# First attention layer: value product packed four ways across PE columns, with softmax denominators moved from a ones column to a GpSimd running sum plus a ones matmul

A Trainium2 kernel in raw Bass, reviewed for correctness before it was run.

## The reference

~~~python
import numpy as np
import jax
import jax.numpy as jnp
def _softmax(x, axis=-1):
    return jax.nn.softmax(x, axis=axis)
def _gelu(x):
    return jax.nn.gelu(x, approximate=True)
def _silu(x):
    return jax.nn.silu(x)
def _sigmoid(x):
    return jax.nn.sigmoid(x)
def _layernorm(x, axis=-1, eps=1e-05):
    m = jnp.mean(x, axis=axis, keepdims=True)
    v = jnp.var(x, axis=axis, keepdims=True)
    return (x - m) / jnp.sqrt(v + eps)
def _scatter_add(tgt, idx, src, axis=0):
    return tgt.at[idx].add(src)
def _segment_sum(src, seg, n):
    return jax.ops.segment_sum(src, seg, n)
kernel_name = 'mk_conv_attn_hybrid_d2_conv_nchw128_r2_78ef41'
def setup_inputs(seed: int=0):
    np.random.seed(seed)
    _w = jnp.asarray
    def _rec_inputs():
        import jax
        import jax.numpy as jnp
        _gk = jax.random.key(seed)
        x = -0.0005207 + 1.001 * jax.random.normal(jax.random.fold_in(_gk, 1), (4, 64, 32, 32), jnp.float32)
        return x
    x = _rec_inputs()
    def _L0_conv_setup():
        import jax, jax.numpy as jnp
        import numpy as np
        B, C, H, W = (4, 64, 32, 32)
        MEDIA_C = 32
        key = jax.random.key(seed)
        ks = jax.random.split(key, 5)
        return {'x': jax.random.normal(ks[0], (B, C, H, W), dtype=jnp.float32), 'wq': jax.random.normal(ks[1], (MEDIA_C, C), dtype=jnp.float32) * (1.0 / np.sqrt(C)), 'wk': jax.random.normal(ks[2], (MEDIA_C, C), dtype=jnp.float32) * (1.0 / np.sqrt(C)), 'wv': jax.random.normal(ks[3], (MEDIA_C, C), dtype=jnp.float32) * (1.0 / np.sqrt(C)), 'wo': jax.random.normal(ks[4], (C, MEDIA_C), dtype=jnp.float32) * (1.0 / np.sqrt(MEDIA_C))}
    _L0_conv_all = _L0_conv_setup()
    _L0_conv_in = {k: v for k, v in _L0_conv_all.items() if k in ('wq', 'wk', 'wv', 'wo')}
    del _L0_conv_all
    def _L1_attn_setup():
        import jax, jax.numpy as jnp
        import numpy as np
        key = jax.random.key(seed)
        inputs = jax.random.normal(key, (4, 2048, 64), dtype=jnp.float32)
        return {'inputs': inputs}
    _L1_attn_all = _L1_attn_setup()
    _L1_attn_in = {k: v for k, v in _L1_attn_all.items() if k in ()}
    del _L1_attn_all
    def _L1_ffn_setup():
        import jax, jax.numpy as jnp
        import numpy as np
        B, N, D, C, E, K = (8, 4096, 64, 64, 8, 2)
        key = jax.random.key(seed)
        k0, k1, k2 = jax.random.split(key, 3)
        x = jax.random.normal(k0, (B, N, D), dtype=jnp.float32)
        router_w = jax.random.normal(k1, (D, E), dtype=jnp.float32) * 0.05
        router_b = jnp.zeros((E,), dtype=jnp.float32)
        expert_w = jax.random.normal(k2, (E, D, C), dtype=jnp.float32) * (1.0 / np.sqrt(D))
        expert_b = jnp.zeros((E, C), dtype=jnp.float32)
        return {'x': x, 'router_w': router_w, 'router_b': router_b, 'expert_w': expert_w, 'expert_b': expert_b}
    _L1_ffn_all = _L1_ffn_setup()
    _L1_ffn_in = {k: v for k, v in _L1_ffn_all.items() if k in ('router_w', 'router_b', 'expert_w', 'expert_b')}
    del _L1_ffn_all
    return {'x': x, 'L0_conv_wq': _L0_conv_in['wq'], 'L0_conv_wk': _L0_conv_in['wk'], 'L0_conv_wv': _L0_conv_in['wv'], 'L0_conv_wo': _L0_conv_in['wo'], 'L1_ffn_router_w': _L1_ffn_in['router_w'], 'L1_ffn_router_b': _L1_ffn_in['router_b'], 'L1_ffn_expert_w': _L1_ffn_in['expert_w'], 'L1_ffn_expert_b': _L1_ffn_in['expert_b']}
def reference(x, L0_conv_wq, L0_conv_wk, L0_conv_wv, L0_conv_wo, L1_ffn_router_w, L1_ffn_router_b, L1_ffn_expert_w, L1_ffn_expert_b):
    import jax
    import jax.numpy as jnp
    def _L0_conv_ref(x, wq, wk, wv, wo):
        import jax, jax.numpy as jnp
        import numpy as np
        B, C, H, W = (4, 64, 32, 32)
        MEDIA_C = 32
        b, c, h, w = x.shape
        n = h * w
        xf = x.reshape(b, c, n)
        q = jnp.einsum('mc,bcn->bmn', wq, xf)
        k = jnp.einsum('mc,bcn->bmn', wk, xf)
        v = jnp.einsum('mc,bcn->bmn', wv, xf)
        att = jnp.einsum('bmi,bmj->bij', k, q)
        att = jax.nn.softmax(att, axis=2)
        agg = jnp.einsum('bij,bmj->bmi', att, v)
        out = x + jnp.einsum('cm,bmn->bcn', wo, agg).reshape(b, c, h, w)
        return out
    def _L1_attn_ref(inputs):
        import jax, jax.numpy as jnp
        import numpy as np
        scores = jnp.einsum('bqd,bkd->bqk', inputs, inputs)
        weights = jax.nn.softmax(scores, axis=-1)
        out = jnp.einsum('bqk,bkd->bqd', weights, inputs)
        return out
    def _L1_ffn_ref(x, router_w, router_b, expert_w, expert_b):
        import jax, jax.numpy as jnp
        import numpy as np
        B, N, D, C, E, K = (8, 4096, 64, 64, 8, 2)
        router_probs = jax.nn.softmax(x @ router_w + router_b, axis=-1)
        top_p, top_i = jax.lax.top_k(router_probs, K)
        top_p = top_p / jnp.sum(top_p, axis=-1, keepdims=True)
        expert_out = jnp.einsum('bnd,edc->bnec', x, expert_w) + expert_b
        gathered = jnp.take_along_axis(expert_out, top_i[..., None], axis=2)
        return jnp.einsum('bnk,bnkc->bnc', top_p, gathered)
    def _gn(v, G=32, eps=1e-05):
        B_, C_, H_, W_ = v.shape
        g = v.reshape(B_, G, C_ // G, H_, W_)
        m = jnp.mean(g, axis=(2, 3, 4), keepdims=True)
        s = jnp.var(g, axis=(2, 3, 4), keepdims=True)
        return ((g - m) / jnp.sqrt(s + eps)).reshape(v.shape)
    def _ln_c(v, eps=1e-06):
        m = jnp.mean(v, axis=1, keepdims=True)
        s = jnp.var(v, axis=1, keepdims=True)
        return (v - m) / jnp.sqrt(s + eps)
    def _ln_t(v, eps=1e-05):
        m = jnp.mean(v, axis=-1, keepdims=True)
        s = jnp.var(v, axis=-1, keepdims=True)
        return (v - m) / jnp.sqrt(s + eps)
    def _to_tokens(v):
        B_, C_, H_, W_ = v.shape
        return v.reshape(B_, C_, H_ * W_).transpose(0, 2, 1)
    def _from_tokens(t, like):
        B_, C_, H_, W_ = like.shape
        return t.transpose(0, 2, 1).reshape(B_, C_, H_, W_)
    x = _L0_conv_ref(x, L0_conv_wq, L0_conv_wk, L0_conv_wv, L0_conv_wo)
    t = _to_tokens(x)
    t = t + _L1_attn_ref(_ln_t(t))
    t = t + _L1_ffn_ref(_ln_t(t), L1_ffn_router_w, L1_ffn_router_b, L1_ffn_expert_w, L1_ffn_expert_b)
    x = _from_tokens(t, x)
    return x
_drawn_inputs = setup_inputs
def setup_inputs(seed=0):
    import zlib
    import numpy as np
    out = dict(_drawn_inputs(seed))
    spreads = {'L1_ffn_router_b': (0.0, 0.1), 'L1_ffn_expert_b': (0.0, 0.274)}
    factors = {}
    for name, (base, spread) in spreads.items():
        noise = np.random.default_rng([zlib.crc32(name.encode()), seed]).standard_normal(out[name].shape)
        drawn = base * np.exp(spread * noise) if base else spread * noise
        out[name] = jnp.asarray(drawn.astype(out[name].dtype))
    for name, factor in factors.items():
        out[name] = (out[name] * factor).astype(out[name].dtype)
    return out
~~~

## The kernel before

This version passed the check below.

Parts that the change does not touch are left out, as marked.

~~~python
from contextlib import ExitStack
import concourse.bass as bass
from concourse import mybir
ALU = mybir.AluOpType
ACT = mybir.ActivationFunctionType
AX = mybir.AxisListType
F32 = mybir.dt.float32
F32R = mybir.dt.float32r
F16 = mybir.dt.float16
P = 128
B, C, N, M, E = 4, 64, 1024, 32, 8
CHUNK = 512
T = N // P
EPS = 1e-5
ONE = M
ROW = 3 * M
ROOT_C = float(C) ** 0.5
SHIFT = float(C) / 2
RING = 3
DEEP = 4
def per_tile(name, b):
    return [(f"{name}{t}", b) for t in range(T)]
HEAD = [("w3", 0), ("q", 0), ("k", 0), ("vx", 0)] + per_tile("mx", 0) + [("q", 1), ("k", 1), ("mr", 0)]
FIRST = [("st0", 0), ("st1", 0), ("mx0", 1), ("st2", 0), ("mx1", 1), ("st3", 0), ("mx2", 1), ("mx3", 1), ("st4", 0),
         ("mx4", 1), ("st5", 0), ("mx5", 1), ("st6", 0), ("mx6", 1), ("st7", 0), ("mx7", 1), ("vx", 1), ("mr", 1),
         ("po", 0)]
SECOND = [("st0", 1), ("st1", 1), ("st2", 1), ("q", 2), ("st3", 1), ("k", 2), ("st4", 1), ("vx", 2), ("st5", 1),
          ("uT", 0), ("mx0", 2), ("st6", 1), ("mx1", 2), ("st7", 1), ("mx2", 2)]
THIRD = [("s0", 0), ("mx3", 2), ("s1", 0), ("po", 1), ("mx4", 2), ("s2", 0), ("q", 3), ("s3", 0), ("mx5", 2),
         ("k", 3), ("s4", 0), ("mx6", 2), ("s5", 0), ("uT", 1), ("mx7", 2), ("s6", 0), ("vx", 3), ("s7", 0),
         ("mr", 2), ("mx0", 3), ("mx1", 3)]
FOURTH = [("st0", 2), ("st1", 2), ("mx2", 3), ("st2", 2), ("st3", 2), ("mx3", 3), ("st4", 2), ("st5", 2), ("wT", 0),
          ("st6", 2), ("st7", 2), ("rt", 0), ("mx4", 3)]
FIFTH = [("s0", 1), ("s1", 1), ("mx5", 3), ("po", 2), ("s2", 1), ("s3", 1), ("mx6", 3), ("s4", 1), ("e0", 0),
         ("s5", 1), ("uT", 2), ("mx7", 3), ("e1", 0), ("s6", 1), ("e2", 0), ("s7", 1), ("mr", 3), ("e3", 0)]
SIXTH = [("st0", 3), ("st1", 3), ("st2", 3), ("st3", 3), ("yT", 0), ("st4", 3), ("st5", 3), ("wT", 1), ("st6", 3),
         ("st7", 3), ("rt", 1)]
SEVENTH = [("s0", 2), ("s1", 2), ("po", 3), ("s2", 2), ("s3", 2), ("e0", 1), ("s4", 2), ("e1", 1), ("s5", 2),
           ("uT", 3), ("e2", 1), ("s6", 2), ("e3", 1), ("s7", 2)]
EIGHTH = [("s0", 3), ("s1", 3), ("s2", 3), ("s3", 3), ("yT", 1), ("s4", 3), ("s5", 3), ("wT", 2), ("s6", 3),
          ("rt", 2), ("s7", 3), ("e0", 2)]
TAIL = [("e1", 2), ("e2", 2), ("wT", 3), ("e3", 2), ("rt", 3), ("e0", 3), ("e1", 3), ("e2", 3), ("e3", 3)]
ORDER = HEAD + FIRST + SECOND + THIRD + FOURTH + FIFTH + SIXTH + SEVENTH + EIGHTH + TAIL
PLACE = {use: (n % RING, n) for n, use in enumerate(ORDER)}
def chunk(h):
    return slice(h * CHUNK, (h + 1) * CHUNK)
def col(tile):
    return (tile % 2) * CHUNK + (tile // 2) * P
def build(nc, x, wq, wk, wv, wo, rw, rb, ew, eb, out):
    ctx = ExitStack()
    with ctx:
        def sb(name, shape, dt=F32):
            return ctx.enter_context(nc.sbuf_tensor(name, shape, dt))
        def sem(name):
            return ctx.enter_context(nc.semaphore(name))
        def two(name, shape, dt=F32):
            return [sb(f"{name}_{n}", shape, dt) for n in range(2)]
        ident = sb("ident", [P, P])
        ident_h = sb("ident_h", [P, P], F16)
        ident_r = sb("ident_r", [P, P], F32R)
        filler = sb("filler", [P, CHUNK], F16)
        minus_half = sb("minus_half", [P, T])
        shift = sb("shift", [P, 1])
        ramp = sb("ramp", [P, T, E])
        w3 = sb("w3", [ROW, 2, C])
        wo4 = sb("wo4", [C, 4, M])
        w1 = sb("w1", [P, 2, 3, M], F32R)
        w2 = sb("w2", [P, 2, 3, M], F32R)
        vx1 = sb("vx1", [P, M + C], F32R)
        vx2 = sb("vx2", [P, M + C], F32R)
        wo_blk = sb("wo_blk", [P, 2, C + 1])
        e_in = sb("e_in", [P, E, C])
        e1 = sb("e1", [P, E * C], F32R)
        e2 = sb("e2", [P, E * C], F32R)
        r_in = sb("r_in", [P, E])
        r_blk = sb("r_blk", [P, 2, 2, E], F32R)
        rb_all = sb("rb_all", [P, E])
        eb_in = sb("eb_in", [T * E, C])
        eb_blk = sb("eb_blk", [T * E, T, C])
        tile_mask = sb("tile_mask", [T * E, T])
        xin = sb("xin", [P, B, N])
        xst = sb("xst", [P, N], F32R)
        qst = two("qst", [P, N], F32R)
        kst = two("kst", [P, N], F32R)
        val = two("val", [P, T, C])
        xt = two("xt", [P, T, C])
        tok1 = two("tok1", [P, T, C])
        u = two("u", [P, T, C])
        zst = two("zst", [P, N], F16)
        zsw = two("zsw", [P, N], F16)
        rsum2 = two("rsum2", [P, T])
        tok2 = two("tok2", [P, T, C])
        w_hi = two("w_hi", [P, CHUNK], F32R)
        w_lo = two("w_lo", [P, CHUNK], F32R)
        gate = two("gate", [P, 2 * T, E])
        ob = two("ob", [P, CHUNK])
        rowmax = sb("rowmax", [P, T])
        nmax = sb("nmax", [P, T, ROW + 2], F32R)
        prob1 = sb("prob1", [P, DEEP, N])
        prob2 = sb("prob2", [P, DEEP, N])
        agg = sb("agg", [P, CHUNK])
        rinv1 = sb("rinv1", [P, T])
        tdiv = sb("tdiv", [P, T, C])
        stats1 = sb("stats1", [P, T, 6])
        sm1 = sb("sm1", [P, 7, T])
        cen1 = sb("cen1", [P, T, C])
        uhl = sb("uhl", [P, T, 3, C], F16)
        rinv2 = sb("rinv2", [P, T])
        att2 = sb("att2", [P, CHUNK])
        odiv = sb("odiv", [P, T, C])
# ... lines 111 to 131 left out
        ring = ctx.enter_context(nc.psum_tensor("ring", [P, RING, 2, CHUNK], F32))
        acc1 = ctx.enter_context(nc.psum_tensor("acc1", [P, CHUNK], F32))
        acc2 = ctx.enter_context(nc.psum_tensor("acc2", [P, CHUNK], F32))
# ... lines 135 to 141 left out
        s_w3 = sem("w3_loaded")
        s_wol = sem("wo_loaded")
        s_ew = sem("experts_loaded")
        s_x = [sem(f"x_loaded{b}") for b in range(B)]
        s_wr1 = sem("weights_rounded")
        s_wts = sem("weights_split")
        s_woT = sem("wo_turned")
        s_wblk = sem("wo_blk_ready")
        s_er = sem("experts_rounded")
        s_es = sem("experts_split")
# ... lines 152 to 154 left out
        s_kr = sem("k_rounded")
        s_qk0 = sem("chunk_projected")
        s_qs = sem("q_split")
        s_ks = sem("k_split")
        s_vx = sem("v_and_x_ready")
        s_mx = sem("rowmax_ready")
        s_nm = sem("negmax_split")
        s_mrow = sem("maxrow_ready")
        s_p1 = sem("probs1_ready")
        s_av1 = sem("agg_summed")
        s_agg = sem("agg_ready")
        s_po = sem("projection_read")
        s_t1 = sem("tok1_step")
        s_tk1 = sem("tok1_ready")
        s_ln1 = sem("ln1_step")
        s_ve1 = sem("var1_ready")
        s_cen1 = sem("centered1_ready")
        s_rs1 = sem("rstd1_ready")
        s_un = sem("u_step")
# ... lines 174 to 218 left out
        def filled(engine, name, b):
            buf, n = PLACE[(name, b)]
            engine.wait_ge(s_fill, n + 1)
            return ring[:, buf]
        def flat(buf):
            return buf.rearrange("p a n -> p (a n)")
        class Steps:
            def __init__(self, engine, s, per_image, b):
# ... lines 227 to 233 left out
        block = ctx.enter_context(nc.Block())
        @block.sync
        def _(sp):
            def load_x(b):
                for h in range(2):
                    sp.dma_start(xin[h * C:(h + 1) * C, b, :], x[b].rearrange("c h w -> c (h w)")).then_inc(s_x[b], 16)
            load_x(0)
            for n, w in enumerate((wq, wk, wv)):
                sp.dma_start(w3[n * M:(n + 1) * M, :, :], w.unsqueeze(1).to_broadcast([M, 2, C])).then_inc(s_w3, 16)
            sp.wait_ge(s_const, 1)
            for h in range(2):
                sp.dma_start(wo4[:, 2 * h, :], wo).then_inc(s_wol, 16)
            load_x(1)
            for h in range(2):
                sp.dma_start(e_in[h * C:(h + 1) * C, :, :], ew.rearrange("e d c -> d e c")).then_inc(s_ew, 16)
                sp.dma_start(r_in[h * C:(h + 1) * C, :], rw).then_inc(s_ew, 16)
            sp.dma_start(rb_all[:, :], rb.rearrange("(a e) -> a e", a=1).to_broadcast([P, E])).then_inc(s_ew, 16)
            for t in range(T):
                sp.dma_start(eb_in[t * E:(t + 1) * E, :], eb).then_inc(s_ew, 16)
            for b in range(2, B):
                load_x(b)
            flat_out = out.rearrange("b c h w -> (b c) (h w)")
            for b in range(B - 1):
                sp.wait_ge(s_ob, b + 1)
                for h in range(2):
                    sp.dma_start(flat_out[b * C:(b + 1) * C, chunk(h)], ob[b % 2][h * C:(h + 1) * C, :]).then_inc(s_out[b % 2], 16)
            b = B - 1
            for half_sum in range(2):
                sp.wait_ge(s_ob, B + half_sum)
                lo, hi = half_sum * CHUNK // 2, (half_sum + 1) * CHUNK // 2
                for h in range(2):
                    sp.dma_start(flat_out[b * C:(b + 1) * C, h * CHUNK + lo:h * CHUNK + hi],
                                 ob[b % 2][h * C:(h + 1) * C, lo:hi]).then_inc(s_out[b % 2], 16)
            sp.wait_ge(s_out[0], 2 * 32)
            sp.wait_ge(s_out[1], 3 * 32)
        @block.gpsimd
        def _(pool):
            pool.memset(wo4[:, :, :], 0.0).then_inc(s_const, 1)
            pool.memset(ident[:, :], 0.0).then_inc(s_pool, 1)
            pool.wait_ge(s_pool, 1)
            pool.affine_select(out=ident[:, :], in_=ident[:, :], compare_op=ALU.not_equal, fill=1.0, base=0,
                               pattern=[[-1, P]], channel_multiplier=1).then_inc(s_const, 1)
            pool.memset(nmax[:, :, :].bitcast(F32), 0.0)
            for home in range(2):
                pool.memset(val[home][:, :, M + 1:C], 0.0)
                pool.memset(val[home][:, :, ONE:ONE + 1], 1.0).then_inc(s_pool, 1)
            pool.wait_ge(s_pool, 3)
            pool.memset(qst[0][ROW:ROW + 2, :].bitcast(F32), 1.0).then_inc(s_pool, 1)
            pool.wait_ge(s_pool, 4)
            pool.memset(qst[1][ROW:ROW + 2, :].bitcast(F32), 1.0).then_inc(s_const, 1)
            pool.wait_ge(s_const, 3)
            pool.memset(wo_blk[:, :, :], 0.0).then_inc(s_const, 1)
            pool.memset(minus_half[:, :], -0.5)
            pool.memset(r_blk[:, :, :, :].bitcast(F32), 0.0)
            for home in range(2):
                pool.memset(gate[home][:, T:2 * T, :], 0.0)
            for e in range(E):
                pool.memset(ramp[:, :, e:e + 1], float(E - e))
            pool.memset(tile_mask[:, :], 1.0).then_inc(s_pool, 1)
            pool.wait_ge(s_pool, 5)
            pool.affine_select(out=tile_mask[:, :], in_=tile_mask[:, :], compare_op=ALU.is_ge, fill=0.0, base=0,
                               pattern=[[-E, T]], channel_multiplier=1).then_inc(s_pool, 1)
            pool.wait_ge(s_pool, 6)
            pool.affine_select(out=tile_mask[:, :], in_=tile_mask[:, :], compare_op=ALU.is_ge, fill=0.0, base=E - 1,
                               pattern=[[E, T]], channel_multiplier=-1).then_inc(s_const, 1)
            def rstd(b, s_ve, s_rs, sm):
                pool.wait_ge(s_ve, b + 1)
                pool.tensor_tensor(sm[:, 3, :], sm[:, 2, :], minus_half[:, :], ALU.pow).then_inc(s_rs, 1)
                pool.wait_ge(s_rs, b + 1)
            def split_x(b):
                pool.wait_ge(s_xr, b + 2)
                first = xst[C:P, :]
                pool.tensor_tensor(first, xin[C:P, b, :], first.bitcast(F32), ALU.subtract).then_inc(s_xs, 1)
                pool.wait_ge(s_xs, b + 2)
            def sum_pair(b, g):
                pool.wait_ge(s_prod, (T // 2) * b + g + 1)
                p = prod[:, g]
                pool.tensor_tensor(half[:, :, :, :], p[:, 0:E // 2], p[:, E // 2:E], ALU.add).then_inc(s_half, 1)
                pool.wait_ge(s_half, (T // 2) * b + g + 1)
                pool.tensor_tensor(quart[:, :, :, :], half[:, 0:E // 4], half[:, E // 4:E // 2], ALU.add).then_inc(s_tree, 1)
                pool.wait_ge(s_tree, ((T // 2) * b + g) * 2 + 1)
                pool.tensor_tensor(ysum[:, 2 * g:2 * g + 2, :], quart[:, 0], quart[:, 1], ALU.add).then_inc(s_tree, 1)
                pool.wait_ge(s_tree, ((T // 2) * b + g) * 2 + 2)
            def residual(b):
                pool.tensor_tensor(yres[:, :, :], ysum[:, :, :], tok2[b % 2][:, :, :], ALU.add).then_inc(s_pool, 1)
                pool.wait_ge(s_pool, 7 + b)
                pool.wait_ge(s_gbs, b + 1)
                if b:
                    pool.wait_ge(s_ob, b)
                pool.tensor_tensor(y[:, :, :], yres[:, :, :], ybias[:, :, :], ALU.add).then_inc(s_y, 1)
            def experts(b):
                for g in range(T // 2):
                    sum_pair(b, g)
                residual(b)
            pool.wait_ge(s_const, 5)
            split_x(1)
            split_x(2)
            rstd(0, s_ve1, s_rs1, sm1)
            split_x(3)
            rstd(1, s_ve1, s_rs1, sm1)
            rstd(0, s_ve2, s_rs2, sm2)
            rstd(2, s_ve1, s_rs1, sm1)
            experts(0)
            rstd(1, s_ve2, s_rs2, sm2)
            rstd(3, s_ve1, s_rs1, sm1)
            experts(1)
            rstd(2, s_ve2, s_rs2, sm2)
            rstd(3, s_ve2, s_rs2, sm2)
            pool.wait_ge(s_w, B)
            for b, pairs in ((2, (1, 2, 3)), (3, (0, 1, 2))):
                for n, g in enumerate(pairs):
                    pool.wait_ge(s_prod, (T // 2) * b + g + 1)
                    pool.tensor_tensor(prod[:, g, 0:E // 2], prod[:, g, 0:E // 2], prod[:, g, E // 2:E],
                                       ALU.add).then_inc(s_half, 1)
        @block.tensor
        def _(pe):
            taken = iter(range(len(ORDER)))
            def take(name, b):
                buf, n = PLACE[(name, b)]
                assert n == next(taken), (name, b)
                if n >= RING:
                    pe.wait_ge(*release(*ORDER[n - RING]))
                return ring[:, buf]
            def project_qk(name, b):
                which = "qk".index(name)
# ... lines 359 to 388 left out
            def max_row(b):
                buf = take("mr", b)
                pe.wait_ge(s_nm, 2 * (b + 1))
                for tile in range(T):
                    c = col(tile)
                    mm = pe.matmul(flat(buf)[0:ROW + 2, c:c + P], nmax[:, tile, :], ident_r[:, :], start=True, stop=True)
                mm.then_inc(s_fill, 1)
            def scores1(b, j):
                buf = take(f"st{j}", b)
                if j == 0:
                    pe.wait_ge(s_mrow, 2 * (b + 1))
                home = b % 2
                for h in range(2):
                    mm = pe.matmul(buf[:, h, :], qst[home][0:ROW + 2, col(j):col(j) + P],
                                   kst[home][0:ROW + 2, h * CHUNK:(h + 1) * CHUNK], start=True, stop=True)
                mm.then_inc(s_fill, 1)
            def weigh(acc, stationary, prob, j, s_p, s_sum, b):
                pe.wait_ge(s_p, T * b + j + 1)
                for h in range(2):
                    mm = pe.matmul(acc[h * C:(h + 1) * C, :], stationary[:, j, :], prob[:, j % DEEP, h * CHUNK:(h + 1) * CHUNK],
                                   start=(j == 0), stop=(j == T - 1))
                if j == T - 1:
                    mm.then_inc(s_sum, 1)
            def weigh1(b, j):
                if j == 0 and b:
                    pe.wait_ge(s_agg, b)
                if j == 0 and b == 3:
                    pe.wait_ge(s_gbs, 1)
                weigh(acc1, val[b % 2], prob1, j, s_p1, s_av1, b)
            def weigh2(b, j):
                if j == 0 and b == 0:
                    pe.wait_ge(s_wblk, 2)
                if j == 0 and b in (1, 2):
                    pe.wait_ge(s_oT, b)
                if j == 0 and b == 3:
                    pe.wait_ge(s_gbs, 2)
                weigh(sum2[b], u[b % 2], prob2, j, s_p2, s_av2, b)
            def weigh_pair1(b, j):
                weigh1(b, j)
                weigh1(b, j + 1)
            def weigh_pair2(b, j):
                weigh2(b, j)
                weigh2(b, j + 1)
            def project_out(b):
                buf = take("po", b)
                pe.wait_ge(s_agg, b + 1)
                if b == 0:
                    pe.wait_ge(s_wblk, 2)
                for t in range(4):
                    o = (t % 2) * 2 * (C + 1)
                    mm = pe.matmul(buf[:, t // 2, o:o + 2 * (C + 1)], agg[:, t * P:(t + 1) * P],
                                   wo_blk[:, :, :].rearrange("p h c -> p (h c)"), start=True, stop=True)
                mm.then_inc(s_fill, 1)
            def u_transposed(b):
                buf = take("uT", b)
                pe.wait_ge(s_uh, b + 1)
                pe.wait_ge(s_u, b + 1)
                for which in (1, 0):
                    for tile in range(T):
                        c = col(tile)
                        mm = pe.transpose(buf[:, which, :].bitcast(F16)[:, c:c + P],
# ... lines 450 to 453 left out
            def scores2(b, j):
# ... lines 455 to 459 left out
                for h in range(2):
                    pe.matmul(buf[:, h, :], z, straight[:, h * CHUNK:(h + 1) * CHUNK], start=True, stop=False)
                    mm = pe.matmul(buf[:, h, :], z, swapped[:, h * CHUNK:(h + 1) * CHUNK], start=False, stop=True)
                mm.then_inc(s_fill, 1)
# ... lines 464 to 508 left out
            def expert_bias(b):
                pe.wait_ge(s_gt, b + 1)
                pe.matmul(gates_at[b][:, :], gate_t[:, :], eb_blk[:, :, :].rearrange("p t c -> p (t c)"),
                          start=True, stop=True).then_inc(s_gb, 1)
            def start_sums(b, tiles, bank):
                for t in tiles:
                    pe.matmul(bank[:, t % len(tiles) * P:(t % len(tiles) + 1) * P],
# ... lines 516 to 521 left out
            def add_experts(b, t, n, where, last):
                for e in range(n):
                    mm = pe.matmul(where, prod[:, t, e].rearrange("p h c -> p (h c)"), ident[:, :],
                                   start=False, stop=(last and e == n - 1))
                mm.then_inc(s_sums, 1)
            def keep_clock(n, bank=acc1):
                for _ in range(n):
                    pe.matmul(bank[:, :], filler[:, 0:P], filler[:, :], start=True, stop=True)
            pe.wait_ge(s_filler, 1)
            keep_clock(9)
            buf = take("w3", 0)
            pe.wait_ge(s_const, 2)
            pe.wait_ge(s_w3, 3 * 16)
            pe.transpose(buf[:, 0, 0:ROW], w3[:, :, :].rearrange("p a c -> p (a c)"), ident[0:ROW, 0:ROW]).then_inc(s_fill, 1)
            keep_clock(2)
            pe.wait_ge(s_wts, 3)
            project_qk("q", 0)
            project_qk("k", 0)
            project_v(0)
            for tile in range(T):
                max_scores(0, tile)
                if tile >= RING - 1:
                    keep_clock(2)
            pe.wait_ge(s_wol, 2 * 16)
            pe.transpose(acc2[:, 0:C], wo4[:, :, :].rearrange("p a m -> p (a m)"), ident[0:C, 0:C]).then_inc(s_woT, 1)
            project_qk("q", 1)
            project_qk("k", 1)
            keep_clock(3)
            max_row(0)
            keep_clock(3)
            scores1(0, 0)
            scores1(0, 1)
            max_scores(1, 0)
# ... lines 555 to 748 left out
        def _(act):
# ... lines 750 to 752 left out
            def round_q(b):
                act.activation(qst[b % 2][0:ROW, :], flat(filled(act, "q", b))[0:ROW, :], ACT.Copy).then_inc(s_qr, 1)
            def round_k(b):
                act.activation(kst[b % 2][0:ROW, :], flat(filled(act, "k", b))[0:ROW, :], ACT.Copy).then_inc(s_kr, 1)
            def values(b):
                buf = filled(act, "vx", b)
                b4 = buf[:, :, 0:4 * (M + C)].rearrange("p a (t c) -> p a t c", c=M + C)
                act.activation(val[b % 2][:, :, 0:M].rearrange("p (a t) c -> p a t c", a=2), b4[:, :, :, 0:M],
                               ACT.Copy).then_inc(s_vx, 1)
                if b >= 2:
                    act.wait_ge(s_tk1, b - 1)
                act.activation(xt[b % 2][:, :, :].rearrange("p (a t) c -> p a t c", a=2), b4[:, :, :, M:M + C],
                               ACT.Copy).then_inc(s_vx, 1)
            def max_row(b):
                buf = filled(act, "mr", b)
                act.activation(kst[b % 2][ROW:ROW + 2, 0:CHUNK], buf[ROW:ROW + 2, 0, :], ACT.Copy).then_inc(s_mrow, 1)
            def exp1(b, j):
                act.activation(prob1[:, j % DEEP, :], flat(filled(act, f"st{j}", b)), ACT.Exp).then_inc(s_p1, 1)
            def exp2(b, j):
                act.activation(prob2[:, j % DEEP, :], flat(filled(act, f"s{j}", b)), ACT.Exp, bias=shift[:, :],
                               accum_out=rsum2[b % 2][:, j:j + 1]).then_inc(s_p2, 1)
            def copy_agg(b):
                act.wait_ge(s_av1, b + 1)
                act.activation(agg[:, :], acc1[:, :], ACT.Copy).then_inc(s_agg, 1)
            def copy_att2(b):
                act.wait_ge(s_av2, b + 1)
                act.activation(att2[:, :], sum2[b][:, :], ACT.Copy).then_inc(s_att2, 1)
# ... lines 780 to 810 left out
            act.activation(vx1[:, 0:M], buf[:, 0, 2 * M:3 * M], ACT.Copy).then_inc(s_wr1, 1)
            for name, dst, s_rounded in (("q", qst[0], s_qr), ("k", kst[0], s_kr)):
                k, used = PLACE[(name, 0)]
                for h in range(2):
                    if h == 0:
                        act.wait_ge(s_qk0, 1 if name == "q" else 2)
                    else:
                        act.wait_ge(s_fill, used + 1)
                    act.activation(dst[0:ROW, chunk(h)], ring[0:ROW, k, h, :], ACT.Copy).then_inc(s_rounded, 1)
            act.wait_ge(s_const, 3)
            values(0)
            round_x(1)
            round_q(1)
            round_k(1)
            max_row(0)
            for j in range(4):
                exp1(0, j)
            act.wait_ge(s_ew, (5 + T) * 16)
            act.activation(e1[:, :], e_in[:, :, :].rearrange("p e c -> p (e c)"), ACT.Copy).then_inc(s_er, 1)
            act.wait_ge(s_const, 5)
            for h in range(2):
                rows = slice(h * C, (h + 1) * C)
# ... lines 833 to 929 left out
            act.wait_ge(s_sums, 4)
            act.activation(ob[0][:, :], acc1[:, :], ACT.Copy).then_inc(s_ob, 1)
            copy_gates(3)
            b = B - 1
            act.wait_ge(s_out[b % 2], 32)
            act.wait_ge(s_sums, 6)
            act.activation(ob[b % 2][:, 0:CHUNK // 2], acc1[:, 0:CHUNK // 2], ACT.Copy).then_inc(s_ob, 1)
            act.wait_ge(s_sums, 8)
            act.activation(ob[b % 2][:, CHUNK // 2:CHUNK], acc2[:, 0:CHUNK // 2], ACT.Copy).then_inc(s_ob, 1)
        @block.vector
        def _(dve):
# ... lines 941 to 950 left out
            def row_max(b, tile):
                dve.tensor_reduce(rowmax[:, tile:tile + 1], flat(filled(dve, f"mx{tile}", b)), AX.X, ALU.max).then_inc(s_mx, 1)
            def negate_max(b):
                dve.wait_ge(s_mx, T * (b + 1))
                hi = nmax[:, :, ROW:ROW + 1]
                rm = rowmax[:, :].unsqueeze(2)
                dve.tensor_scalar(hi, rm, -1.0, None, ALU.mult).then_inc(s_nm, 1)
                dve.wait_ge(s_nm, 2 * b + 1)
                dve.scalar_tensor_tensor(out=nmax[:, :, ROW + 1:ROW + 2], in0=rm, scalar=-1.0, in1=hi.bitcast(F32),
                                         op0=ALU.mult, op1=ALU.subtract).then_inc(s_nm, 1)
            def max_row(b):
                buf = filled(dve, "mr", b)
                dve.tensor_copy(kst[b % 2][ROW:ROW + 2, CHUNK:N], buf[ROW:ROW + 2, 1, :]).then_inc(s_mrow, 1)
            def tokens1(b):
                buf = filled(dve, "po", b)
                po = buf[:, :, 0:4 * (C + 1)].rearrange("p a (t c) -> p a t c", c=C + 1)
                r4 = rinv1[:, :].rearrange("p (a t) -> p a t", a=2).unsqueeze(3)
                dve.reciprocal(r4, po[:, :, :, C:C + 1]).then_inc(s_t1, 1)
                dve.wait_ge(s_t1, b + 1)
                dve.tensor_tensor(tdiv[:, :, :].rearrange("p (a t) c -> p a t c", a=2), po[:, :, :, 0:C],
                                  r4.to_broadcast([P, 2, 4, C]), ALU.mult).then_inc(s_po, 1)
                dve.wait_ge(s_po, b + 1)
                dve.wait_ge(s_vx, 2 * b + 2)
                dve.tensor_tensor(tok1[b % 2][:, :, :], tdiv[:, :, :], xt[b % 2][:, :, :], ALU.add).then_inc(s_tk1, 1)
            def norm_stats(tok, s_tok, stats, sm, cen, s_ln, s_ve, s_cen, b):
                dve.wait_ge(s_tok, b + 1)
                ln = Steps(dve, s_ln, 3, b)
                for tile in range(T):
                    last = dve.bn_stats(stats[:, tile, :], tok[:, tile, :])
                ln.then(last)
                mean_e, var_e, mean_o, var_o = (stats[:, :, k] for k in (1, 2, 4, 5))
                dve.tensor_tensor(sm[:, 0, :], mean_e, mean_o, ALU.subtract)
                dve.scalar_tensor_tensor(out=sm[:, 4, :], in0=var_e, scalar=C * EPS, in1=var_o, op0=ALU.add, op1=ALU.add)
                ln.then(dve.tensor_tensor(sm[:, 1, :], mean_e, mean_o, ALU.add))
                dve.scalar_tensor_tensor(out=sm[:, 5, :], in0=sm[:, 0, :], scalar=C / 4.0, in1=sm[:, 0, :],
                                         op0=ALU.mult, op1=ALU.mult)
                ln.then(dve.tensor_scalar(sm[:, 6, :], sm[:, 1, :], -ROOT_C / 2, None, ALU.mult))
                ln.end()
                dve.tensor_tensor(sm[:, 2, :], sm[:, 4, :], sm[:, 5, :], ALU.add).then_inc(s_ve, 1)
                dve.scalar_tensor_tensor(out=cen[:, :, :], in0=tok[:, :, :], scalar=ROOT_C, in1=wide(sm[:, 6, :], C),
                                         op0=ALU.mult, op1=ALU.add).then_inc(s_cen, 1)
            def stats_of_1(b):
                norm_stats(tok1[b % 2], s_tk1, stats1, sm1, cen1, s_ln1, s_ve1, s_cen1, b)
            def stats_of_2(b):
                norm_stats(tok2[b % 2], s_tk2, stats2, sm2, cen2, s_ln2, s_ve2, s_cen2, b)
            def normalize1(b):
                own = u[b % 2]
                dve.wait_ge(s_cen1, b + 1)
                dve.wait_ge(s_rs1, b + 1)
                dve.tensor_tensor(own[:, :, :], cen1[:, :, :], wide(sm1[:, 3, :], C), ALU.mult).then_inc(s_un, 1)
                dve.wait_ge(s_un, b + 1)
                dve.tensor_copy(uhl[:, :, 0, :], own[:, :, :]).then_inc(s_uh1, 1)
# ... lines 1003 to 1007 left out
            def tokens2(b):
                if b < B - 1:
                    dve.wait_ge(s_p2, T * (b + 1))
                    dve.reciprocal(rinv2[:, :], rsum2[b % 2][:, :]).then_inc(s_t2, 1)
                dve.wait_ge(s_t2, b + 1)
                dve.wait_ge(s_o, b + 1)
                dve.tensor_tensor(odiv[:, :, :], sum2[b][:, :].rearrange("p (t c) -> p t c", c=C), wide(rinv2[:, :], C),
                                  ALU.mult).then_inc(s_oT, 1)
                dve.wait_ge(s_oT, b + 1)
                if b >= 2:
                    dve.wait_ge(s_y, b - 1)
                dve.tensor_tensor(tok2[b % 2][:, :, :], odiv[:, :, :], tok1[b % 2][:, :, :], ALU.add).then_inc(s_tk2, 1)
            def normalize2(b):
                dve.wait_ge(s_cen2, b + 1)
                dve.wait_ge(s_rs2, b + 1)
                dve.tensor_tensor(wn[:, :, :], cen2[:, :, :], wide(sm2[:, 3, :], C), ALU.mult).then_inc(s_w, 1)
            def split_w(b):
                buf, _ = PLACE[("wT", b)]
# ... lines 1026 to 1028 left out
            def top2(b):
# ... lines 1030 to 1032 left out
                dve.tensor_tensor(lg_1[:, :, :], parts[:, :, 0, :],
                                  rb_all[:, :].unsqueeze(1).to_broadcast([P, T, E]), ALU.add).then_inc(s_lg1, 1)
                dve.wait_ge(s_lg1, b + 1)
                dve.tensor_tensor(lg[:, :, :], parts[:, :, 1, :], lg_1[:, :, :], ALU.add).then_inc(s_lg, 1)
                dve.wait_ge(s_lg, b + 1)
                top = Steps(dve, s_top, 9, b)
# ... lines 1039 to 1060 left out
                top.end()
                dve.tensor_tensor(own[:, 0:T, :], pick1[:, :, :], pick2[:, :, :], ALU.add).then_inc(s_gate, 1)
            def weigh_experts(b, g):
                buf = filled(dve, f"e{g}", b)
# ... lines 1065 to 1071 left out
                dve.tensor_tensor(prod[:, g].rearrange("p e h c -> p h e c"), buf.rearrange("p h (e c) -> p h e c", c=C),
                                  gates, ALU.mult).then_inc(s_prod, 1)
            dve.memset(filler[:, :], 1.0).then_inc(s_filler, 1)
            dve.wait_ge(s_const, 2)
            dve.tensor_copy(ident_r[:, :], ident[:, :])
            dve.tensor_tensor(vx1[:, M:M + C], ident[:, 0:C], ident[:, C:P], ALU.add).then_inc(s_wts, 1)
            dve.memset(shift[:, :], -SHIFT).then_inc(s_shift, 1)
            def split_x0(h):
# ... lines 1080 to 1084 left out
            dve.wait_ge(s_wr1, 4)
            dve.tensor_tensor(w2[:, :, :, :], buf[:, 0, 0:2 * M].rearrange("p (a m) -> p a m", a=2).unsqueeze(2)
                              .to_broadcast([P, 2, 3, M]), w1[:, :, :, :].bitcast(F32), ALU.subtract).then_inc(s_wts, 1)
            dve.memset(vx2[:, M:M + C].bitcast(F32), 0.0)
            dve.tensor_tensor(vx2[:, 0:M], buf[:, 0, 2 * M:3 * M], vx1[:, 0:M].bitcast(F32), ALU.subtract).then_inc(s_wts, 1)
            split_x0(1)
            for name, dst, rows, s_rounded, s_split in (("q", qst[0], slice(M, 2 * M), s_qr, s_qs),
                                                        ("k", kst[0], slice(2 * M, 3 * M), s_kr, s_ks)):
                k, _ = PLACE[(name, 0)]
# ... lines 1094 to 1096 left out
                    dve.tensor_tensor(lo, ring[rows, k, h, :], lo.bitcast(F32), ALU.subtract).then_inc(s_split, 1)
            for tile in range(T):
                row_max(0, tile)
            dve.wait_ge(s_const, 4)
            negate_max(0)
            split_q(1)
            max_row(0)
            split_k(1)
            dve.wait_ge(s_woT, 1)
            for h in range(2):
                dve.memset(wo_blk[h * C + ONE:h * C + ONE + 1, h, C:C + 1], 1.0)
                dve.tensor_copy(wo_blk[h * C:(h + 1) * C, h, 0:C], acc2[h * C:(h + 1) * C, 0:C]).then_inc(s_wblk, 1)
            for tile in range(T):
                row_max(1, tile)
            negate_max(1)
            dve.wait_ge(s_er, 3)
            dve.tensor_tensor(e2[:, :], e_in[:, :, :].rearrange("p e c -> p (e c)"), e1[:, :].bitcast(F32),
                              ALU.subtract).then_inc(s_es, 1)
            for h in range(2):
                rows = slice(h * C, (h + 1) * C)
                dve.tensor_tensor(r_blk[rows, h, 1, :], r_in[rows, :], r_blk[rows, h, 0, :].bitcast(F32),
                                  ALU.subtract).then_inc(s_es, 1)
            dve.wait_ge(s_const, 5)
            dve.tensor_tensor(eb_blk[:, :, :], eb_in[:, :].unsqueeze(1).to_broadcast([T * E, T, C]),
                              tile_mask[:, :].unsqueeze(2).to_broadcast([T * E, T, C]), ALU.mult).then_inc(s_es, 1)
            dve.tensor_copy(ident_h[:, :], ident[:, :])
            max_row(1)
# ... lines 1124 to 1186 left out
            dve.wait_ge(s_p2, T * B)
            dve.reciprocal(rinv2[:, :], rsum2[1][:, :]).then_inc(s_t2, 1)
            weigh_experts(2, 0)
            tokens2(3)
# ... lines 1191 to 1200 left out
            dve.wait_ge(s_prod, (T // 2) * B)
            dve.tensor_tensor(prod[:, g, 0:E // 2], prod[:, g, 0:E // 2], prod[:, g, E // 2:E], ALU.add).then_inc(s_tail_v, 1)
            dve.wait_ge(s_tail_v, 1)
            dve.tensor_tensor(prod[:, g, 0:E // 4], prod[:, g, 0:E // 4], prod[:, g, E // 4:E // 2],
                              ALU.add).then_inc(s_tail_v, 1)
_INS = ["x", "L0_conv_wq", "L0_conv_wk", "L0_conv_wv", "L0_conv_wo", "L1_ffn_router_w", "L1_ffn_router_b",
        "L1_ffn_expert_w", "L1_ffn_expert_b"]
def kernel(**inputs):
# ... lines 1209 to 1214 left out
    for name in _INS:
        a = _np.ascontiguousarray(inputs[name])
        arrays[f"in_{name}"] = a
        args.append(nc.dram_tensor(f"in_{name}", a.shape, _mybir.dt.from_np(a.dtype), kind="ExternalInput").ap())
    shape = inputs["x"].shape
    args.append(nc.dram_tensor("out_0", shape, _mybir.dt.float32, kind="ExternalOutput").ap())
# ... lines 1221 to 1223 left out
~~~

## The change

The change removes the padding from the first attention's value product. `val` keeps only its 32 real columns, and each probability tile is multiplied in four 32-column PE tiles that cover the four token quarters. The softmax denominators no longer ride along as a ones column. GpSimd adds tiles 0 to 6 into `psum`, and PE sums `psum` and the last tile over partitions with a `ones` matmul into the other half of `acc1`. The output projection becomes block-diagonal over four quarters, and `pick` extracts the denominators of the four quarters.

~~~diff
--- before.py
+++ after.py
@@ -17,8 +17,9 @@
 ROOT_C = float(C) ** 0.5
 SHIFT = float(C) / 2
 RING = 3
 DEEP = 4
+QUARTER = N // 4
 def per_tile(name, b):
     return [(f"{name}{t}", b) for t in range(T)]
 HEAD = [("w3", 0), ("q", 0), ("k", 0), ("vx", 0)] + per_tile("mx", 0) + [("q", 1), ("k", 1), ("mr", 0)]
 FIRST = [("st0", 0), ("st1", 0), ("mx0", 1), ("st2", 0), ("mx1", 1), ("st3", 0), ("mx2", 1), ("mx3", 1), ("st4", 0),
@@ -63,13 +64,15 @@
         shift = sb("shift", [P, 1])
         ramp = sb("ramp", [P, T, E])
         w3 = sb("w3", [ROW, 2, C])
         wo4 = sb("wo4", [C, 4, M])
+        ones = sb("ones", [P, M])
         w1 = sb("w1", [P, 2, 3, M], F32R)
         w2 = sb("w2", [P, 2, 3, M], F32R)
         vx1 = sb("vx1", [P, M + C], F32R)
         vx2 = sb("vx2", [P, M + C], F32R)
-        wo_blk = sb("wo_blk", [P, 2, C + 1])
+        wo_blk = sb("wo_blk", [P, 4, C])
+        pick = sb("pick", [P, 4])
         e_in = sb("e_in", [P, E, C])
         e1 = sb("e1", [P, E * C], F32R)
         e2 = sb("e2", [P, E * C], F32R)
         r_in = sb("r_in", [P, E])
@@ -81,9 +84,9 @@
         xin = sb("xin", [P, B, N])
         xst = sb("xst", [P, N], F32R)
         qst = two("qst", [P, N], F32R)
         kst = two("kst", [P, N], F32R)
-        val = two("val", [P, T, C])
+        val = two("val", [P, T, M])
         xt = two("xt", [P, T, C])
         tok1 = two("tok1", [P, T, C])
         u = two("u", [P, T, C])
         zst = two("zst", [P, N], F16)
@@ -97,8 +100,9 @@
         rowmax = sb("rowmax", [P, T])
         nmax = sb("nmax", [P, T, ROW + 2], F32R)
         prob1 = sb("prob1", [P, DEEP, N])
         prob2 = sb("prob2", [P, DEEP, N])
+        psum = sb("psum", [P, N])
         agg = sb("agg", [P, CHUNK])
         rinv1 = sb("rinv1", [P, T])
         tdiv = sb("tdiv", [P, T, C])
         stats1 = sb("stats1", [P, T, 6])
@@ -160,8 +164,9 @@
         s_mx = sem("rowmax_ready")
         s_nm = sem("negmax_split")
         s_mrow = sem("maxrow_ready")
         s_p1 = sem("probs1_ready")
+        s_ps = sem("probs1_added")
         s_av1 = sem("agg_summed")
         s_agg = sem("agg_ready")
         s_po = sem("projection_read")
         s_t1 = sem("tok1_step")
@@ -239,11 +244,9 @@
                     sp.dma_start(xin[h * C:(h + 1) * C, b, :], x[b].rearrange("c h w -> c (h w)")).then_inc(s_x[b], 16)
             load_x(0)
             for n, w in enumerate((wq, wk, wv)):
                 sp.dma_start(w3[n * M:(n + 1) * M, :, :], w.unsqueeze(1).to_broadcast([M, 2, C])).then_inc(s_w3, 16)
-            sp.wait_ge(s_const, 1)
-            for h in range(2):
-                sp.dma_start(wo4[:, 2 * h, :], wo).then_inc(s_wol, 16)
+            sp.dma_start(wo4[:, :, :], wo.unsqueeze(1).to_broadcast([C, 4, M])).then_inc(s_wol, 16)
             load_x(1)
             for h in range(2):
                 sp.dma_start(e_in[h * C:(h + 1) * C, :, :], ew.rearrange("e d c -> d e c")).then_inc(s_ew, 16)
                 sp.dma_start(r_in[h * C:(h + 1) * C, :], rw).then_inc(s_ew, 16)
@@ -267,34 +270,32 @@
             sp.wait_ge(s_out[0], 2 * 32)
             sp.wait_ge(s_out[1], 3 * 32)
         @block.gpsimd
         def _(pool):
-            pool.memset(wo4[:, :, :], 0.0).then_inc(s_const, 1)
+            pool.memset(ones[:, :], 1.0).then_inc(s_const, 1)
             pool.memset(ident[:, :], 0.0).then_inc(s_pool, 1)
             pool.wait_ge(s_pool, 1)
             pool.affine_select(out=ident[:, :], in_=ident[:, :], compare_op=ALU.not_equal, fill=1.0, base=0,
                                pattern=[[-1, P]], channel_multiplier=1).then_inc(s_const, 1)
-            pool.memset(nmax[:, :, :].bitcast(F32), 0.0)
-            for home in range(2):
-                pool.memset(val[home][:, :, M + 1:C], 0.0)
-                pool.memset(val[home][:, :, ONE:ONE + 1], 1.0).then_inc(s_pool, 1)
+            pool.memset(nmax[:, :, :].bitcast(F32), 0.0).then_inc(s_pool, 1)
+            pool.wait_ge(s_pool, 2)
+            pool.memset(qst[0][ROW:ROW + 2, :].bitcast(F32), 1.0).then_inc(s_pool, 1)
             pool.wait_ge(s_pool, 3)
-            pool.memset(qst[0][ROW:ROW + 2, :].bitcast(F32), 1.0).then_inc(s_pool, 1)
-            pool.wait_ge(s_pool, 4)
             pool.memset(qst[1][ROW:ROW + 2, :].bitcast(F32), 1.0).then_inc(s_const, 1)
             pool.wait_ge(s_const, 3)
+            pool.memset(pick[:, :], 0.0)
             pool.memset(wo_blk[:, :, :], 0.0).then_inc(s_const, 1)
             pool.memset(minus_half[:, :], -0.5)
             pool.memset(r_blk[:, :, :, :].bitcast(F32), 0.0)
             for home in range(2):
                 pool.memset(gate[home][:, T:2 * T, :], 0.0)
             for e in range(E):
                 pool.memset(ramp[:, :, e:e + 1], float(E - e))
             pool.memset(tile_mask[:, :], 1.0).then_inc(s_pool, 1)
-            pool.wait_ge(s_pool, 5)
+            pool.wait_ge(s_pool, 4)
             pool.affine_select(out=tile_mask[:, :], in_=tile_mask[:, :], compare_op=ALU.is_ge, fill=0.0, base=0,
                                pattern=[[-E, T]], channel_multiplier=1).then_inc(s_pool, 1)
-            pool.wait_ge(s_pool, 6)
+            pool.wait_ge(s_pool, 5)
             pool.affine_select(out=tile_mask[:, :], in_=tile_mask[:, :], compare_op=ALU.is_ge, fill=0.0, base=E - 1,
                                pattern=[[E, T]], channel_multiplier=-1).then_inc(s_const, 1)
             def rstd(b, s_ve, s_rs, sm):
                 pool.wait_ge(s_ve, b + 1)
@@ -315,27 +316,45 @@
                 pool.tensor_tensor(ysum[:, 2 * g:2 * g + 2, :], quart[:, 0], quart[:, 1], ALU.add).then_inc(s_tree, 1)
                 pool.wait_ge(s_tree, ((T // 2) * b + g) * 2 + 2)
             def residual(b):
                 pool.tensor_tensor(yres[:, :, :], ysum[:, :, :], tok2[b % 2][:, :, :], ALU.add).then_inc(s_pool, 1)
-                pool.wait_ge(s_pool, 7 + b)
+                pool.wait_ge(s_pool, 6 + b)
                 pool.wait_ge(s_gbs, b + 1)
                 if b:
                     pool.wait_ge(s_ob, b)
                 pool.tensor_tensor(y[:, :, :], yres[:, :, :], ybias[:, :, :], ALU.add).then_inc(s_y, 1)
             def experts(b):
                 for g in range(T // 2):
                     sum_pair(b, g)
                 residual(b)
+            def add_probs(b, tiles):
+                for j in tiles:
+                    pool.wait_ge(s_p1, T * b + j + 1)
+                    if j == 1:
+                        if b:
+                            pool.wait_ge(s_av1, b)
+                        pool.tensor_tensor(psum[:, :], prob1[:, 0, :], prob1[:, 1, :], ALU.add).then_inc(s_ps, 1)
+                    else:
+                        pool.wait_ge(s_ps, (T - 2) * b + j - 1)
+                        pool.tensor_tensor(psum[:, :], psum[:, :], prob1[:, j % DEEP, :], ALU.add).then_inc(s_ps, 1)
             pool.wait_ge(s_const, 5)
             split_x(1)
+            add_probs(0, range(1, T - 1))
             split_x(2)
+            add_probs(1, range(1, 3))
             rstd(0, s_ve1, s_rs1, sm1)
+            add_probs(1, range(3, 5))
             split_x(3)
+            add_probs(1, range(5, T - 1))
             rstd(1, s_ve1, s_rs1, sm1)
+            add_probs(2, range(1, 3))
             rstd(0, s_ve2, s_rs2, sm2)
+            add_probs(2, range(3, T - 1))
             rstd(2, s_ve1, s_rs1, sm1)
             experts(0)
+            add_probs(3, range(1, 3))
             rstd(1, s_ve2, s_rs2, sm2)
+            add_probs(3, range(3, T - 1))
             rstd(3, s_ve1, s_rs1, sm1)
             experts(1)
             rstd(2, s_ve2, s_rs2, sm2)
             rstd(3, s_ve2, s_rs2, sm2)
@@ -408,37 +427,54 @@
                     mm = pe.matmul(acc[h * C:(h + 1) * C, :], stationary[:, j, :], prob[:, j % DEEP, h * CHUNK:(h + 1) * CHUNK],
                                    start=(j == 0), stop=(j == T - 1))
                 if j == T - 1:
                     mm.then_inc(s_sum, 1)
+            def quarter(prob, q):
+                return prob.rearrange("p (h q n) -> p q h n", h=2, q=4)[:, q]
             def weigh1(b, j):
                 if j == 0 and b:
                     pe.wait_ge(s_agg, b)
                 if j == 0 and b == 3:
                     pe.wait_ge(s_gbs, 1)
-                weigh(acc1, val[b % 2], prob1, j, s_p1, s_av1, b)
+                pe.wait_ge(s_p1, T * b + j + 1)
+                for q in range(4):
+                    pe.matmul(acc1[q * M:(q + 1) * M, 0:QUARTER], val[b % 2][:, j, :],
+                              quarter(prob1[:, j % DEEP, :], q), start=(j == 0), stop=False)
+            def sum_probs(b):
+                for q in range(4):
+                    pe.matmul(acc1[q * M:(q + 1) * M, QUARTER:2 * QUARTER], ones[:, :],
+                              quarter(prob1[:, (T - 1) % DEEP, :], q), start=False, stop=False)
+                pe.wait_ge(s_ps, (T - 2) * (b + 1))
+                for q in range(4):
+                    mm = pe.matmul(acc1[q * M:(q + 1) * M, QUARTER:2 * QUARTER], ones[:, :], quarter(psum[:, :], q),
+                                   start=False, stop=True)
+                mm.then_inc(s_av1, 1)
             def weigh2(b, j):
                 if j == 0 and b == 0:
-                    pe.wait_ge(s_wblk, 2)
+                    pe.wait_ge(s_wblk, 4)
                 if j == 0 and b in (1, 2):
                     pe.wait_ge(s_oT, b)
                 if j == 0 and b == 3:
                     pe.wait_ge(s_gbs, 2)
                 weigh(sum2[b], u[b % 2], prob2, j, s_p2, s_av2, b)
             def weigh_pair1(b, j):
                 weigh1(b, j)
                 weigh1(b, j + 1)
+                if j + 1 == T - 1:
+                    sum_probs(b)
             def weigh_pair2(b, j):
                 weigh2(b, j)
                 weigh2(b, j + 1)
             def project_out(b):
                 buf = take("po", b)
                 pe.wait_ge(s_agg, b + 1)
                 if b == 0:
-                    pe.wait_ge(s_wblk, 2)
-                for t in range(4):
-                    o = (t % 2) * 2 * (C + 1)
-                    mm = pe.matmul(buf[:, t // 2, o:o + 2 * (C + 1)], agg[:, t * P:(t + 1) * P],
-                                   wo_blk[:, :, :].rearrange("p h c -> p (h c)"), start=True, stop=True)
+                    pe.wait_ge(s_wblk, 4)
+                for h in range(2):
+                    pe.matmul(buf[:, h, 0:4 * C], agg[:, h * P:(h + 1) * P], wo_blk[:, :, :].rearrange("p q c -> p (q c)"),
+                              start=True, stop=True)
+                    mm = pe.matmul(buf[:, h, 4 * C:4 * C + 4], agg[:, QUARTER + h * P:QUARTER + (h + 1) * P], pick[:, :],
+                                   start=True, stop=True)
                 mm.then_inc(s_fill, 1)
             def u_transposed(b):
                 buf = take("uT", b)
                 pe.wait_ge(s_uh, b + 1)
@@ -541,9 +577,9 @@
             for tile in range(T):
                 max_scores(0, tile)
                 if tile >= RING - 1:
                     keep_clock(2)
-            pe.wait_ge(s_wol, 2 * 16)
+            pe.wait_ge(s_wol, 16)
             pe.transpose(acc2[:, 0:C], wo4[:, :, :].rearrange("p a m -> p (a m)"), ident[0:C, 0:C]).then_inc(s_woT, 1)
             project_qk("q", 1)
             project_qk("k", 1)
             keep_clock(3)
@@ -766,8 +802,12 @@
             def max_row(b):
                 buf = filled(act, "mr", b)
                 act.activation(kst[b % 2][ROW:ROW + 2, 0:CHUNK], buf[ROW:ROW + 2, 0, :], ACT.Copy).then_inc(s_mrow, 1)
             def exp1(b, j):
+                if j >= DEEP:
+                    act.wait_ge(s_ps, (T - 2) * b + max(j - DEEP, 1))
+                elif b:
+                    act.wait_ge(s_ps, (T - 2) * b)
                 act.activation(prob1[:, j % DEEP, :], flat(filled(act, f"st{j}", b)), ACT.Exp).then_inc(s_p1, 1)
             def exp2(b, j):
                 act.activation(prob2[:, j % DEEP, :], flat(filled(act, f"s{j}", b)), ACT.Exp, bias=shift[:, :],
                                accum_out=rsum2[b % 2][:, j:j + 1]).then_inc(s_p2, 1)
@@ -816,9 +856,8 @@
                         act.wait_ge(s_qk0, 1 if name == "q" else 2)
                     else:
                         act.wait_ge(s_fill, used + 1)
                     act.activation(dst[0:ROW, chunk(h)], ring[0:ROW, k, h, :], ACT.Copy).then_inc(s_rounded, 1)
-            act.wait_ge(s_const, 3)
             values(0)
             round_x(1)
             round_q(1)
             round_k(1)
@@ -962,14 +1001,15 @@
                 buf = filled(dve, "mr", b)
                 dve.tensor_copy(kst[b % 2][ROW:ROW + 2, CHUNK:N], buf[ROW:ROW + 2, 1, :]).then_inc(s_mrow, 1)
             def tokens1(b):
                 buf = filled(dve, "po", b)
-                po = buf[:, :, 0:4 * (C + 1)].rearrange("p a (t c) -> p a t c", c=C + 1)
-                r4 = rinv1[:, :].rearrange("p (a t) -> p a t", a=2).unsqueeze(3)
-                dve.reciprocal(r4, po[:, :, :, C:C + 1]).then_inc(s_t1, 1)
+                po = buf[:, :, 0:4 * C].rearrange("p h (q c) -> p q h c", c=C)
+                sums = buf[:, :, 4 * C:4 * C + 4].rearrange("p h q -> p q h")
+                r4 = rinv1[:, :].rearrange("p (q h) -> p q h", h=2)
+                dve.reciprocal(r4, sums).then_inc(s_t1, 1)
                 dve.wait_ge(s_t1, b + 1)
-                dve.tensor_tensor(tdiv[:, :, :].rearrange("p (a t) c -> p a t c", a=2), po[:, :, :, 0:C],
-                                  r4.to_broadcast([P, 2, 4, C]), ALU.mult).then_inc(s_po, 1)
+                dve.tensor_tensor(tdiv[:, :, :].rearrange("p (q h) c -> p q h c", h=2), po,
+                                  r4.unsqueeze(3).to_broadcast([P, 4, 2, C]), ALU.mult).then_inc(s_po, 1)
                 dve.wait_ge(s_po, b + 1)
                 dve.wait_ge(s_vx, 2 * b + 2)
                 dve.tensor_tensor(tok1[b % 2][:, :, :], tdiv[:, :, :], xt[b % 2][:, :, :], ALU.add).then_inc(s_tk1, 1)
             def norm_stats(tok, s_tok, stats, sm, cen, s_ln, s_ve, s_cen, b):
@@ -1102,11 +1142,11 @@
             split_q(1)
             max_row(0)
             split_k(1)
             dve.wait_ge(s_woT, 1)
-            for h in range(2):
-                dve.memset(wo_blk[h * C + ONE:h * C + ONE + 1, h, C:C + 1], 1.0)
-                dve.tensor_copy(wo_blk[h * C:(h + 1) * C, h, 0:C], acc2[h * C:(h + 1) * C, 0:C]).then_inc(s_wblk, 1)
+            for q in range(4):
+                dve.memset(pick[q * M:q * M + 1, q:q + 1], 1.0)
+                dve.tensor_copy(wo_blk[q * M:(q + 1) * M, q, :], acc2[q * M:(q + 1) * M, 0:C]).then_inc(s_wblk, 1)
             for tile in range(T):
                 row_max(1, tile)
             negate_max(1)
             dve.wait_ge(s_er, 3)
~~~

## The check

The check is the build for the chip, then a run in the instruction-level simulator with its race detector on. The run must end, and the outputs must be finite and agree with the reference within bounds. The ways it can end:

A. it passes
B. a data race: two accesses to the same memory (SBUF, PSUM or DRAM) that nothing orders, a PSUM bank conflict among them
C. a semaphore race: a wait that different increments can meet, or an increment or clear that is not ordered with a wait and can change what the wait sees
D. deadlock or hang: instructions wait on each other for ever, whether the build finds the cycle, the simulator stops, or the run times out
E. NaN or inf turns up in an output or on the way
F. wrong values: finite, but they differ from the reference by more than the check allows
G. a read of memory that was never written or still holds another tile's data, or an access out of bounds
H. the build refuses the kernel: no space, an operand or instruction that the hardware rules do not allow, or a check of the builder such as low-precision accumulation
I. the chip stops the program with an error

## The review, before the run

**prob1 (ACT writes; PE and now GpSimd read).** `add_probs` waits `s_p1 >= T*b+j+1`, so tile j is written; the j=1 add waits for 8b+2, which covers tiles 0 and 1. After the add of tile j, `s_ps` is 6b+j. `exp1` for j = 4, 5, 6, 7 waits for 6b + 1, 1, 2, 3. These are the adds that read tiles 0, 1, 2, 3, so slot reuse is safe. For j < 4 of the next image it waits for 6b, the end of all earlier adds. Tile 7 is read only by PE in `weigh1` and `sum_probs`. `sum_probs(b)` precedes `project_out(b)`, which precedes `st0` of image b+1 in `ORDER`.

**psum.** Each in-place add waits for the one before it. PE reads after `s_ps >= 6(b+1)`. The next image's first add waits `s_av1 >= b`, which the last `ones` matmul raises. Safe.

**acc1 and written bits.** `weigh1` at j=0 starts each 32-partition quadrant. By the Trainium skill's PSUM page this clears the bits of the whole bank there, including columns 256:512. The first `ones` matmul with `start=False` therefore overwrites leftover `keep_clock` or older data, and the second accumulates. Each quadrant's last matmul has `stop=True`. All 128 × 512 words are written before `copy_agg` reads them. The next image's `weigh1` still waits for `s_agg`.

**Layout.** `quarter` q takes tokens h·512 + q·128 + n, and `col(tile)` gives the same for tile = 2q + h. `project_out` puts quarter q, half h at `buf[:, h, q*64:]` and its sum at column 256+q. `tokens1` reads both as "p q h" and writes "p (q h)". These agree. The product has one PSUM input and three free dims, as before.

**Weights.** The broadcast DMA fills all four copies in `wo4`, so the transpose gives wo^T on every quadrant. One DMA matches `s_wol >= 16`. DVE clears neither `pick` nor `wo_blk`; the Pool memsets come before `s_const` = 4, which DVE awaits in front of `negate_max(0)`. Four `s_wblk` increments match both visible waits of 4.

**Renumbered semaphores.** `s_pool`: ident 1, nmax 2, qst[0] 3, tile_mask 4 and 5, residual 6+b. The waits match. `s_const` still reaches 1 to 5 in order. `ones` is covered by PE's wait for 2. Dropping ACT's wait for 3 is harmless: `val` has no memset left, and the qst memsets are on partitions 96 and 97, which ACT does not write. `scores1` still sees them through `s_const` 4, `s_nm` and `s_mrow`.

**Deadlock through the longer Pool queue.**
- `rstd(0, s_ve1)` sits behind tiles 1 and 2 of image 1. `st2` of image 1 precedes `uT(0)`.
- `rstd(0, s_ve2)` sits behind `exp1(2,2)`, and `st2(2)` precedes `wT(0)`.
- `exp1(2,7)` needs tile 3's add, which sits behind `rstd(0, s_ve2)`. `wT(0)` precedes `st6(2)`, so ACT must already have passed `copy_att2(0)`.
- Image 3 has the same shape around `wT(1)`. `experts(0)` precedes its adds, and `yT(0)` precedes `st4(3)`.
- `split_x(3)` stands before the adds of tiles 5 and 6 of image 1. If ACT ran `round_x(3)` after `copy_agg(1)`, the two would wait on each other. That ACT line is not shown. `vx(2)` comes after `st4(1)`, so its natural place is near `exp1(1,5)`, just where Pool has the split.

**Build rules.** The q=3 matmuls write from partition 96 with 32 columns, which the skill's TensorE page allows. The moving operand is [128, 2, 128] against a flat [32, 256] output, with equal counts. SBUF grows by about 2.6 KiB per partition, well within room; PSUM is unchanged at eight banks.

**Numerics.** All fp32, and scores have the row maximum subtracted. The sum order changes only rounding.

**Least trust:** the placement of `split_x(3)` against the unseen ACT order, then the builder's view of the four column tiles and the strided moving operand.

Chances: A 75%, B 3%, C 1%, D 7%, E 1%, F 4%, G 1%, H 7%, I 1%.

Forecast: A

## The result

The version failed with a data race.

~~~text
RaceCondition: Serialization hazard (Pool instruction with Q7 core 4 reading SBUF partitions 64-79 then Pool instruction with Q7 core 0 reading SBUF partitions 64-79): the earlier instruction is Pool instruction #41 and engine Pool is only synchronized with Pool instructions through #40 when the current instruction issues; two Q7 cores both reading, or both writing, the same 16 SBUF partitions at the same time can corrupt data and hang the Pool engine (seen on trn2 hardware). Make the Pool engine wait for the earlier instruction's completion before it issues the current one.
Earlier instruction:
I-165 :  PL TensorTensor wait:S[probs1_added]>=9 out=[dt.float32@psum_set:[[1024, 128], [1, 1024]]] in=[dt.float32@psum_set:[[1024, 128], [1, 1024]], dt.float32@prob1_set:[[4096, 128], [1, 1024]]] op=AluOpType.add  update:S[probs1_added]++1
Current instruction:
I-167 :  PL TensorTensor wait:S[x_rounded]>=5 out=[dt.float32r@xst_set+65536:[[1024, 64], [1, 1024]]] in=[dt.float32@xin_set+265216:[[4096, 64], [1, 1024]], dt.float32@xst_set+65536:[[1024, 64], [1, 1024]]] op=AluOpType.subtract  update:S[x_split]++1
~~~

## The repair

A later version passed the same check. Against the failing version:

~~~diff
--- before.py
+++ after.py
@@ -328,20 +328,20 @@
                 residual(b)
             def add_probs(b, tiles):
                 for j in tiles:
                     pool.wait_ge(s_p1, T * b + j + 1)
                     if j == 1:
                         if b:
                             pool.wait_ge(s_av1, b)
                         pool.tensor_tensor(psum[:, :], prob1[:, 0, :], prob1[:, 1, :], ALU.add).then_inc(s_ps, 1)
                     else:
-                        pool.wait_ge(s_ps, (T - 2) * b + j - 1)
                         pool.tensor_tensor(psum[:, :], psum[:, :], prob1[:, j % DEEP, :], ALU.add).then_inc(s_ps, 1)
+                    pool.wait_ge(s_ps, (T - 2) * b + j)
             pool.wait_ge(s_const, 5)
             split_x(1)
             add_probs(0, range(1, T - 1))
             split_x(2)
             add_probs(1, range(1, 3))
             rstd(0, s_ve1, s_rs1, sm1)
             add_probs(1, range(3, 5))
             split_x(3)
             add_probs(1, range(5, T - 1))
~~~

## Why

**The fault.** `add_probs` waits for the previous add before each in-place add, and no call waits for the last add of its own batch. The failing line is `pool.wait_ge(s_ps, (T - 2) * b + j - 1)`, which stands in front of the add. When a batch ends, its last add is still open while Pool goes on to the next helper.

The message identifies the pair. I-165 waits for `probs1_added` >= 9. With T = 8 that is 6b + j - 1 = 9, and j runs only to 6, so b = 1 and j = 4. This is the last add of `add_probs(1, range(3, 5))`.

I-167 waits for `x_rounded` >= 5, which is b + 2 with b = 3: `split_x(3)`, the next helper in Pool's order. Its offsets agree: 65536 = 64 × 1024 in `xst`, and 265216 = 64 × 4096 + 3 × 1024 in `xin`.

The add covers 128 partitions, so the checker has Q7 core 4 reading partitions 64-79. The split works on `first = xst[C:P, :]`, 64 partitions from 64. The checker has core 0 reading 64-79 there, so it counts cores from the instruction's start partition.

The two instructions share no bytes. They share partitions, read by different cores, and the check forbids that unless Pool has waited for the earlier instruction. Pool is synchronized only through #40, and the add is #41.

**Why no other wait helps.** `s_ps` is new, so the diff shows every use of it. I-165 raises it to 10.

- On ACT, `exp1` of image 1 waits for at most 9 (tile 7: 6 + 3), and `exp1(2, 0)` waits for 12.
- On PE, `sum_probs(1)` waits for 12.
- The adds of tiles 5 and 6 that make 12 stand behind `split_x(3)` on Pool. Anything that `split_x(3)` needs must therefore come before those waits for 12, or the kernel could not end.

So `s_xr` >= 5 cannot carry the add's completion.

**Other batch ends.** Six of the eight batches are followed by `rstd`, whose visible operands cover all 128 partitions. The same core then takes the same partitions. Only `split_x` starts at 64, and it follows a batch in two places: `split_x(2)` after image 0's adds, and `split_x(3)`.

The report names only the second. `exp1(1, 0)` waits for `s_ps` >= 6, so if ACT's `round_x(2)` comes after it, `s_xr` >= 4 would order the first place. The ACT order there is left out, so this is not settled.

**The repair.** The old wait goes, and `pool.wait_ge(s_ps, (T - 2) * b + j)` stands after the add, in both branches. After the add of tile j, `s_ps` is 6b + j, so each add is awaited before Pool issues anything else. Before `split_x(3)` the value is 10, which is I-165's own increment.

The trailing wait also does the removed wait's work. It orders each in-place add of `psum` behind the one before, across batch borders too. This is a real wait on completion, so it cures the fault and does not merely silence the check. The repair has no other lines.

The repaired version passed with `split_x(3)` still between the two batches, so that placement does not deadlock.

## On a chip

The tool message says that two Q7 cores reading the same 16 partitions at once can corrupt data and hang the Pool engine, and that this was seen on trn2 hardware. The Trainium skill's GPSIMD page supports the overlap, since completion does not hold back the next Pool instruction and the cores are not synchronized with each other. The harm from two reads rests on the message alone, and no run shown here measures whether these two instructions would overlap on a chip.

## The review in hindsight

The review forecast A and gave B 3%. What went wrong is an omission. "Each in-place add waits for the one before it" and the verdict "Safe." hold for the bytes of `psum`. The review checked who reads and writes the bytes of `psum` and `prob1`, and did not ask whether Pool instructions without shared bytes need an order. It did not ask what awaits the last add of each batch.

The code showed the gap. `split_x`, `rstd` and `sum_pair` each end by waiting for their own increment, and the Pool memsets of `qst` at partition 96 have waits on both sides. `add_probs` waits only in front of the add. `residual` also leaves its last add open, but no `split_x` follows it. Next to it, `first = xst[C:P, :]` starts at partition 64 while the adds start at 0.

The review named the placement of `split_x(3)` as least trusted, which is the right place, but only as a possible deadlock against ACT. The repaired version keeps that placement and passes.

## What to carry to other kernels

When new work is slipped between existing GpSimd helpers, check each seam: is the last instruction of the inserted batch awaited before the next Pool instruction issues? Compare start partitions as well as bytes, because the check reports two Q7 cores reading the same 16 partitions even when the tensors are unrelated. A wait in front of each instruction orders a chain inside itself but leaves its last link open; a wait behind each one covers the last link too. Neither covers the seam where the batch begins, which depends on the Pool instruction before it.
